# A change to a kernel

A Trainium2 kernel in raw Bass. Each change is traced through the code before it is run; then its result is given, and at the end why.

## The inputs

From the reference program:

~~~python
kernel_name = 'mk_vit_tower_d2_tok_img1024_r4_e45bf7'
~~~

The reference program's inputs, by name, type and shape:

~~~text
x: float32 [32, 3, 96, 96]
L0_tok_W_lin: float32 [256, 768]
L0_tok_b_lin: float32 [256]
L0_tok_class_token: float32 [1, 1, 256]
L0_tok_position_embeddings: float32 [1, 37, 256]
L0_attn_wq: float32 [16, 64, 256]
L0_attn_wk: float32 [16, 64, 256]
L0_attn_wv: float32 [16, 64, 256]
L0_attn_wo: float32 [256, 1024]
L0_ffn_w1: float32 [256, 1024]
L0_ffn_b1: float32 [1024]
L0_ffn_w2: float32 [1024, 256]
L0_ffn_b2: float32 [256]
L1_attn_Wq: float32 [256, 1024]
L1_attn_Wk: float32 [256, 1024]
L1_attn_Wv: float32 [256, 1024]
L1_attn_Wo: float32 [1024, 256]
L1_attn_bo: float32 [256]
L1_ffn_gate_weight: float32 [8, 256]
L1_ffn_w1: float32 [8, 1024, 256]
L1_ffn_b1: float32 [8, 1024]
L1_ffn_w2: float32 [8, 256, 1024]
L1_ffn_b2: float32 [8, 256]
~~~

## The kernel

This version passes the check below. Parts that the changes do not touch are left out, as marked.

~~~python
from contextlib import ExitStack
import concourse.bass as bass
from concourse import mybir
F32 = mybir.dt.float32
F32R = mybir.dt.float32r
BF16 = mybir.dt.bfloat16
I32 = mybir.dt.int32
ALU = mybir.AluOpType
ACT = mybir.ActivationFunctionType
AX_X = mybir.AxisListType.X
P = 128
B, C, IMG, PATCH = 32, 3, 96, 16
SIDE = IMG // PATCH
TOK = SIDE * SIDE + 1
D = 256
KD = D // P
KF = C * PATCH * PATCH // P
HEADS, DH = 16, 64
HD = HEADS * DH
KO = HD // P
FF = 1024
KH = FF // P
E = 8
TOPK = 4 * 256 * 6
NLOG = B * TOK * E
GI = 3
GW = GI * TOK + 1
NG = -(-B // GI)
NTOK = [min(GI, B - g * GI) * TOK for g in range(NG)]
T = (NG - 1) * GW + NTOK[-1]
VLAG = 2
LAG = 3
GC = 3
CW = GC * GW
NC = -(-NG // GC)
CHUNKS = [(c * CW, min(CW, T - c * CW)) for c in range(NC)]
MW = 2 * -(-T // (2 * NC))
MCHUNKS = [(c * MW, min(MW, T - c * MW)) for c in range(NC)]
GROUPS = [list(range(c * GC, min((c + 1) * GC, NG))) for c in range(NC)]
QH = 4
NQ = HEADS // QH
QUADS = [(c, g, t) for c in range(NC) for g in GROUPS[c] for t in range(NQ)]
EPS = 1e-5
UNIT = 256.0
MAGIC = 1.5 * 2.0 ** 23
KNOT = 64.0
MAGIC_KNOT = MAGIC * KNOT
BL = 32
BIG = 3.4028234663852886e38
S_POS = 0
S_CLS = S_POS + KD * TOK
S_BLIN = S_CLS + KD
S_BO = S_BLIN + KD
# ... lines 54 to 57 left out
S_GATE = S_B2M + KD * E
S_END = S_GATE + KD * E
SPLITS = 4
NP = KH * NC // 2
PIECE = KD * 1024
WSLOTS = 4
def vit_tower(nc, x, w_lin, weights, small, ident_in, mask_in, b1_in, out):
    with ExitStack() as ctx:
        def sb(name, shape, dt=F32):
            return ctx.enter_context(nc.sbuf_tensor(name, shape, dt))
        def sem(name):
            return ctx.enter_context(nc.semaphore(name))
# ... lines 70 to 74 left out
        work = sb("work", [P, HEADS, CW])
        vbuf = sb("vbuf", [P, 2, HD])
        probs = sb("probs", [P, 4, QH * GW])
        probsT = sb("probsT", [P, 2, QH * GW])
# ... lines 79 to 89 left out
        identb = sb("identb", [P, P], BF16)
        maskb = sb("maskb", [P, 2, QH, GW], BF16)
# ... lines 92 to 94 left out
        c_knot0 = sb("c_knot0", [P, 1])
        c_knot1 = sb("c_knot1", [P, 1])
        negmax = sb("negmax", [P, 4 * QH])
        maxes = sb("maxes", [P, 4 * QH])
        sums = sb("sums", [P, 4 * QH])
        rsum = sb("rsum", [P, 4 * QH])
        count = sb("count", [P, 2])
# ... lines 102 to 110 left out
        bank = {n: ctx.enter_context(nc.psum_tensor(n, [P, 512], F32))
                for n in ("D0", "D1", "S0", "S1", "T0", "T1", "O0", "O1")}
        BD = [bank["D0"], bank["D1"]]
        BS = [bank["S0"], bank["S1"]]
        BT = [bank["T0"], bank["T1"]]
        BO = [bank["O0"], bank["O1"]]
        BH = BD + BS
        small_in = sem("small_in")
        mats_in = sem("mats_in")
        raw_in = [sem("raw_in0"), sem("raw_in1")]
        patch_in = [sem(f"patch_in{n}") for n in range(NC - 1)]
# ... lines 122 to 140 left out
        qk_act = [sem(f"qk_act{n}") for n in range(2)]
# ... lines 142 to 144 left out
        s_mm = [sem(f"s_mm{n}") for n in range(2)]
        s_max = [sem(f"s_max{n}") for n in range(2)]
        s_exp = [sem(f"s_exp{n}") for n in range(2)]
# ... lines 148 to 150 left out
        t_dve = [sem(f"t_dve{n}") for n in range(2)]
        o_mm = [sem(f"o_mm{n}") for n in range(2)]
        o_high = [sem(f"o_high{n}") for n in range(2)]
        o_low = [sem(f"o_low{n}") for n in range(2)]
# ... lines 155 to 188 left out
        FIRST_W = 1 + NC
        NSTART = FIRST_W + 1
        NPIECE = FIRST_W + len(weights)
        def piece_split(i):
            return (start_split, i + 1) if i < NSTART else (pool_split, i - NSTART + 1)
        def piece_place(i):
            if i == 0:
                return [wslot[:, WSLOTS - 1, k, 0:KF * D] for k in range(2)]
            if i < FIRST_W:
                c = i - 1
                return [hid[:, c % 2, k, 0:KF * CHUNKS[c][1]] for k in range(2)]
            return [wslot[:, (i - FIRST_W) % WSLOTS, k, :] for k in range(2)]
        def piece_raw(i):
            if 2 <= i <= 3:
                n = KF * CW
                return work[:, :, :].rearrange("p m n -> p (m n)")[:, (i - 2) * n:(i - 2) * n + piece_size(i)]
            if i == 4:
                return vbuf[:, :, :].rearrange("p s n -> p (s n)")[:, 0:piece_size(i)]
            return raw[:, (i if i < 2 else i - 3) % 2, 0:piece_size(i)]
        def landed(eng, i):
            if 2 <= i <= 4:
                eng.wait_ge(patch_in[i - 2], 16)
            else:
                k = i if i < 2 else i - 3
                eng.wait_ge(raw_in[k % 2], 16 * (k // 2 + 1))
        def piece_size(i):
            return KF * D if i == 0 else KF * CHUNKS[i - 1][1] if i < FIRST_W else PIECE
# ... lines 216 to 226 left out
        W_QKVO = [0, 6]
        W_FF, W_MOE = 4, 10
        def weight(j, k, width):
            return wslot[:, j % WSLOTS, k, :].rearrange("p (a n) -> p a n", n=width)
        def wait_weight(eng, j):
            eng.wait_ge(*piece_split(FIRST_W + j))
        def heads(t):
            return [2 * QH * (t // 2) + t % 2 + 2 * i for i in range(QH)]
        def cols(g):
            return slice(g * GW, g * GW + NTOK[g])
# ... lines 237 to 246 left out
        def ff_rows(p, k):
            c, m = 2 * p // KH, 2 * p % KH
            return hid[:, c % 2, k, :].rearrange("p (m n) -> p m n", n=CW)[:, m:m + 2, 0:CHUNKS[c][1]]
        def moe_add(pool, e, c, dc):
            a, w = MCHUNKS[c]
            j = (e * NC + c) * KD + dc
            pool.wait_ge(m_y, j + 1)
            if j >= KD * NC:
                pool.wait_ge(h_moe, j - KD * NC + 1)
            nc.gpsimd.tensor_tensor(h[:, dc, a:a + w], h[:, dc, a:a + w], moe_y(j)[:, 0:w],
                                    ALU.add).then_inc(h_moe, 1)
        def moe_first(pool, j):
            c, dc = j // KD, j % KD
            a, w = MCHUNKS[c]
            pool.wait_ge(gb_act, c + 1)
            pool.wait_ge(m_y, j + 1)
            y = moe_y0(j)[:, 0:w]
            nc.gpsimd.tensor_tensor(y, y, moe_gate(0, c)[:, 0:w], ALU.mult).then_inc(y0_gated, 1)
            pool.wait_ge(y0_gated, j + 1)
            nc.gpsimd.tensor_tensor(h[:, dc, a:a + w], h[:, dc, a:a + w], y, ALU.add).then_inc(h_moe, 1)
        def moe_y0(j):
            return vbuf[:, j // 3, j % 3 * CW:(j % 3 + 1) * CW] if j < 6 else probs[:, j - 6, 0:CW]
        def moe_g(s):
            return work[:, s % 4, :]
        def moe_y(j):
            return work[:, 4 + j % 4, :]
        def moe_gate(e, c):
            return work[:, 8 + (e % 2) * NC + c, :]
        def heads_out(k, c, t, a, nt):
            m = QH * (t // 2)
            return hid[:, c % 2, k, :].rearrange("p (m n) -> p m n", n=CW)[:, m:m + QH, a:a + nt]
        def out_pair(pair, nt):
            return BO[pair % 2][:, 0:QH * GW].rearrange("p (m n) -> p m n", n=GW)[:, :, 0:nt]
        def quads(c):
            mine = [q for q in range(len(QUADS)) if QUADS[q][0] == c]
            tail = LAG + VLAG
            n = 2 * KO // tail
            steps = [(q, None, ()) for q in mine]
            for k in range(tail):
                ms = range(k * n, (k + 1) * n if k < tail - 1 else 2 * KO) if c + 1 < NC else ()
                steps.append((mine[-1] + 1 + k, k, ms))
            return mine, steps
        def qk_sides(l, c):
            if c == 0:
                sides = [(2 * l, i) for i in range(2 - l, NC)]
                return {5 * k: v for k, v in enumerate(sides)}, {5 * k + 4: v for k, v in enumerate(sides)}
            if c == 1:
                return {}, {}
            return {2 * KO - 4: (2 * l + 1, c - 2)}, {2 * KO - 1: (2 * l + 1, c - 2)}
        block = ctx.enter_context(nc.Block())
        @block.sync
        def _(sp):
            for i in range(NPIECE):
# ... lines 300 to 311 left out
                if 0 < i < FIRST_W:
                    dst = dst.rearrange("p (k n) -> p k n", k=KF)
                sp.dma_start(dst, src).then_inc(patch_in[i - 2] if 2 <= i <= 4 else raw_in[(i if i < 2 else i - 3) % 2], 16)
                if i == 1:
                    sp.dma_start(prm[:, :], small).then_inc(small_in, 16)
# ... lines 317 to 334 left out
            def split(i):
                pool.wait_ge(high_ready, i + 1)
                high, low = piece_place(i)
                nc.gpsimd.tensor_tensor(low, piece_raw(i), high.bitcast(F32), ALU.subtract).then_inc(pool_split, 1)
            def split_part(i, k):
                pool.wait_ge(high_ready, i + 1)
                high, low = piece_place(i)
                sl = slice(k * PIECE // SPLITS, (k + 1) * PIECE // SPLITS)
                nc.gpsimd.tensor_tensor(low[:, sl], piece_raw(i)[:, sl], high.bitcast(F32)[:, sl],
                                        ALU.subtract).then_inc(pool_split if k == SPLITS - 1 else pool_part, 1)
# ... lines 345 to 393 left out
        def _(pe):
            def hidden(slot, kk, a, w):
                return [hid[:, slot, k, kk * CW + a:kk * CW + a + w] for k in range(2)]
            def normed(kk, sl):
                return [xn[:, k, kk, sl] for k in range(2)]
# ... lines 399 to 409 left out
            NORMED = [h_set, h_attn[0], h_ff, h_attn[1]]
            def mean(n, c):
                a, w = CHUNKS[c]
                pe.wait_ge(NORMED[n], KD * (c + 1))
                if c >= 1:
                    pe.wait_ge(ln_xc[n], c)
                for k in range(KD):
                    mm = pe.matmul(BT[0][:, 0:w], mean_w[:, :], h[:, k, a:a + w],
                                   start=(k == 0), stop=(k == KD - 1))
                mm.then_inc(ln_mean[n], 1)
            def variance(n, c):
                a, w = CHUNKS[c]
                pe.wait_ge(ln_sq[n], c + 1)
                if c >= 1:
                    pe.wait_ge(ln_out[n], c)
                for k in range(KD):
                    mm = pe.matmul(BT[1][:, 0:w], mean_w[:, :], sq[:, k, 0:w],
                                   start=(k == 0), stop=(k == KD - 1))
                mm.then_inc(ln_var[n], 1)
            def attention(l, n):
                q_w, k_w, v_w, o_w = (W_QKVO[l] + i for i in range(4))
                def project_qk(c, ms):
                    if not ms:
                        return
                    a, w = CHUNKS[c]
                    means, variances = qk_sides(l, c)
                    if 0 in ms:
                        pe.wait_ge(ln_out[n], c + 1)
                    for m in ms:
                        j = 2 * KO * c + m
                        wj = (q_w, k_w)[m // KO]
                        if c == 0 and m % KO == 0:
                            wait_weight(pe, wj)
                        if m >= 4:
                            pe.wait_ge(qk_act[l], j - 3)
                        elif m < 2 and c >= 1:
                            pe.wait_ge((v_act, v_dve)[m][l], GROUPS[c - 1][-1] + 1)
                        elif c >= 1:
                            pe.wait_ge(s_exp[l], QH * (quads(c - 1)[0][-1] + m - 2))
                        elif m < 2 and l == 0:
                            pe.wait_ge(h_set, KD * (NC - 1) + m + 1)
                        elif l == 1 and c == 0:
                            pe.wait_ge(ff_t, KH * NC - 3 + m)
                        mc = m % KO
                        split_products(pe, BH[m % 4][:, 0:w],
                                       lambda i: [weight(wj, k, HD)[:, i, mc * P:(mc + 1) * P] for k in range(2)],
                                       lambda i: normed(i, slice(a, a + w)), KD, qk_mm[l])
                        if m in means:
                            if c >= 1:
                                pe.wait_ge(t_dve[l], quads(c - 1)[0][-1] + 1)
                            mean(*means[m])
                        if m in variances:
                            variance(*variances[m])
                def project_v(g):
                    if g == 0:
                        wait_weight(pe, v_w)
                    c = g // GC
                    for half in range(2):
                        if g == 0:
                            pe.wait_ge(qk_act[l], 2 * KO - 3 + half)
                        elif g % GC == 0:
                            pe.wait_ge(h_attn[l], KD * (c - 1) + half + 1)
                        else:
                            pe.wait_ge((v_act, v_dve)[half][l], g)
                        split_products(pe, BD[half][0:NTOK[g], :],
                                       lambda i: normed(i, cols(g)),
                                       lambda i: [weight(v_w, k, HD)[:, i, half * 512:(half + 1) * 512]
                                                  for k in range(2)], KD, v_mm[l])
                def scores(q):
                    c, g, t = QUADS[q]
                    nt, a = NTOK[g], g * GW - CHUNKS[c][0]
                    if q == 0:
                        pe.wait_ge(masks, 2)
                        pe.wait_ge(mats_in, 64)
                    if t == 0 and g % GC == 0:
                        pe.wait_ge(qk_act[l], 2 * KO * (c + 1))
                    if q >= 2:
                        pe.wait_ge(s_exp[l], QH * (q - 1))
                    bank4 = BS[q % 2][0:nt, 0:QH * GW].rearrange("p (h n) -> p h n", h=QH)[:, :, 0:nt]
                    pe.matmul(bank4, identb[0:nt, 0:nt], maskb[0:nt, l, :, 0:nt], start=True, stop=False,
                              skip_group_check=True)
                    r = DH * (t % 2)
                    for i, hd in enumerate(heads(t)):
                        mm = pe.matmul(BS[q % 2][0:nt, i * GW:i * GW + nt],
                                       work[r:r + DH, hd // 2, a:a + nt], work[r:r + DH, KO + hd // 2, a:a + nt],
                                       start=False, stop=(i == QH - 1), skip_group_check=True)
                    mm.then_inc(s_mm[l], 1)
                def transposes(q):
                    c, g, t = QUADS[q]
                    nt = NTOK[g]
                    pe.wait_ge(p_norm[l], q + 1)
                    if t == 0 and g % GC == 0 and qk_sides(l, c)[0]:
                        norm, chunk = list(qk_sides(l, c)[0].values())[-1]
                        pe.wait_ge(ln_out[norm], chunk + 1)
                    if q >= 2:
                        pe.wait_ge(t_dve[l], q - 1)
                    for i in range(QH):
                        mm = pe.transpose(BT[q % 2][0:nt, i * GW:i * GW + nt],
                                          probs[0:nt, q % 4, i * GW:i * GW + nt], ident[0:nt, 0:nt])
                    mm.then_inc(t_mm[l], 1)
                def values(q):
                    c, g, t = QUADS[q]
                    nt = NTOK[g]
                    pe.wait_ge(t_dve[l], q + 1)
                    if t == 0:
                        pe.wait_ge(v_act[l], g + 1)
                        pe.wait_ge(v_dve[l], g + 1)
                    if q >= 4:
                        pe.wait_ge(o_low[l], q // 2 - 1)
                    r = DH * (t % 2)
                    for i, hd in enumerate(heads(t)):
                        mm = pe.matmul(BO[q // 2 % 2][r:r + DH, i * GW:i * GW + nt],
                                       vbuf[0:nt, g % 2, hd * DH:(hd + 1) * DH],
                                       probsT[0:nt, q % 2, i * GW:i * GW + nt], start=True, stop=True,
                                       skip_group_check=True)
                    mm.then_inc(o_mm[l], 1)
                def project_out(c):
                    a, w = CHUNKS[c]
                    if c == 0:
                        wait_weight(pe, o_w)
                    pe.wait_ge(o_low[l], NQ // 2 * (GROUPS[c][-1] + 1))
                    for dc in range(KD):
                        if c + 1 < NC:
                            pe.wait_ge(qk_act[l], 2 * KO * (c + 2) - 3 + dc)
                        else:
                            pe.wait_ge((v_act, v_dve)[dc][l], NG)
                        split_products(pe, BD[dc][:, 0:w],
                                       lambda i: [weight(o_w, k, D)[:, i, dc * P:(dc + 1) * P] for k in range(2)],
                                       lambda i: hidden(c % 2, i, 0, w), KO, out_mm[l])
                project_qk(0, range(2 * KO))
                project_v(0)
                for c in range(NC):
                    mine, steps = quads(c)
                    for q, k, ms in steps:
                        project_qk(c + 1, ms)
                        if q in mine:
                            scores(q)
                            if q % NQ == 0 and q > 0:
                                project_v(q // NQ)
                        if q - LAG in mine:
                            transposes(q - LAG)
                        if q - LAG - VLAG in mine:
                            values(q - LAG - VLAG)
                    if c == NC - 1:
                        pe.wait_ge(t_dve[l], len(QUADS))
                        mean(2 * l + 1, NC - 2)
                    project_out(c)
# ... lines 557 to 611 left out
            def router():
                pe.wait_ge(params, 5)
                for g in range(NG):
                    pe.wait_ge(ln_out[3], g // GC + 1)
                    split_products(pe, BO[0][0:NTOK[g], g * E:(g + 1) * E],
                                   lambda i: normed(i, cols(g)),
                                   lambda i: [gateR[:, k, i * E:(i + 1) * E] for k in range(2)], KD,
                                   log_mm)
            def sum_counts(i):
                pe.wait_ge(cnt_ready, i + 1)
                pe.matmul(BT[1][:, 0:1], mean_w[:, :], count[:, i % 2:i % 2 + 1], start=True,
                          stop=True).then_inc(cnt_mm, 1)
# ... lines 624 to 690 left out
        def _(act):
            def high_part(i):
                landed(act, i)
                if place_free(i):
                    act.wait_ge(*place_free(i))
                nc.scalar.activation(piece_place(i)[0], piece_raw(i), ACT.Copy).then_inc(high_ready, 1)
# ... lines 697 to 700 left out
            def square(n, c):
                w = CHUNKS[c][1]
                act.wait_ge(ln_xc[n], c + 1)
                if c >= 1:
                    act.wait_ge(ln_var[n], c)
                nc.scalar.activation(sq[:, :, 0:w], xc[:, :, 0:w], ACT.Square).then_inc(ln_sq[n], 1)
            def inv_root(n, c):
                w = CHUNKS[c][1]
                act.wait_ge(ln_var[n], c + 1)
                if c >= 1:
                    act.wait_ge(ln_out[n], c)
                nc.scalar.activation(rt[:, 0:w], BT[1][:, 0:w], ACT.Ln,
                                     bias=c_eps[:, 0:1]).then_inc(ln_ln[n], 1)
                act.wait_ge(ln_ln[n], c + 1)
                nc.scalar.activation(rs[:, 0:w], rt[:, 0:w], ACT.Exp, scale=-0.5).then_inc(ln_rs[n], 1)
            def attention(l):
                def move_q(c, ms):
                    if not ms:
                        return
                    w = CHUNKS[c][1]
                    means, variances = qk_sides(l, c)
                    for m in ms:
                        act.wait_ge(qk_mm[l], 2 * KO * c + m + 1)
                        nc.scalar.activation(work[:, m, 0:w], BH[m % 4][:, 0:w], ACT.Copy).then_inc(qk_act[l], 1)
                        if l == 0 and c == 0 and m == 7:
                            high_part(FIRST_W + 3)
                        if m - 1 in means:
                            square(*means[m - 1])
                        if c == 0 and m in variances:
                            inv_root(*variances[m])
                def move_v(g):
                    act.wait_ge(v_mm[l], 2 * g + 1)
                    if g >= 2:
                        act.wait_ge(o_mm[l], NQ * (g - 1))
                    nc.scalar.activation(vbuf[0:NTOK[g], g % 2, 0:512], BD[0][0:NTOK[g], :],
                                         ACT.Copy).then_inc(v_act[l], 1)
                def exps(q):
                    c, g, t = QUADS[q]
                    nt = NTOK[g]
                    act.wait_ge(s_max[l], q + 1)
                    if q >= 4:
                        act.wait_ge(t_mm[l], q - 3)
                    for i in range(QH):
                        k = QH * (q % 4) + i
                        nc.scalar.activation(probs[0:nt, q % 4, i * GW:i * GW + nt],
                                             BS[q % 2][0:nt, i * GW:i * GW + nt], ACT.Exp,
                                             bias=negmax[0:nt, k:k + 1], scale=DH ** -0.5,
                                             accum_out=sums[0:nt, k:k + 1]).then_inc(s_exp[l], 1)
                def high_out(pair):
                    c, g, t = QUADS[2 * pair]
                    nt, a = NTOK[g], g * GW - CHUNKS[c][0]
                    act.wait_ge(o_mm[l], 2 * pair + 2)
                    if c >= 2:
                        act.wait_ge(out_mm[l], KD * (c - 1))
                    nc.scalar.activation(heads_out(0, c, t, a, nt), out_pair(pair, nt),
                                         ACT.Copy).then_inc(o_high[l], 1)
                move_q(0, range(2 * KO))
                move_v(0)
                for c in range(NC):
                    mine, steps = quads(c)
                    if c == NC - 1:
                        high_part(FIRST_W + W_QKVO[l] + 4)
                        high_part(FIRST_W + W_QKVO[l] + 5)
                    for q, k, ms in steps:
                        move_q(c + 1, ms)
                        if q in mine:
                            exps(q)
                            if q % NQ == 0 and q > 0:
                                move_v(q // NQ)
                        if q - LAG - VLAG in mine and (q - LAG - VLAG) % 2:
                            high_out((q - LAG - VLAG) // 2)
                    if c + 1 < NC:
                        for side in qk_sides(l, c + 1)[1].values():
                            inv_root(*side)
                square(2 * l + 1, NC - 2)
# ... lines 776 to 783 left out
            def ff_load(s):
                v = ff_bufs(s // 2)[0][:, s % 2, :]
                act.wait_ge(ff1_mm, s + 1)
                if s // 2 >= 3:
                    act.wait_ge(ff_z, s // 2 - 2)
                nc.scalar.activation(v, BH[s % 4][:, 0:CHUNKS[s // KH][1]], ACT.Identity,
                                     bias=c_magic[:, 0:1], scale=UNIT).then_inc(ff_t, 1)
            def ff_distance(p):
                v, a, y1, y0 = ff_bufs(p)
                act.wait_ge(ff_t, 2 * p + 2)
                if p >= 3:
                    act.wait_ge(ff_q, p - 2)
                nc.scalar.activation(a, v, ACT.Abs, bias=c_magic[:, 1:2]).then_inc(ff_abs, 1)
            def ff_knots(p):
                v, a, y1, y0 = ff_bufs(p)
                act.wait_ge(ff_knot, p + 1)
                if p >= 3:
                    act.wait_ge(ff_hid, 2 * (p - 2))
                nc.scalar.activation(y0, y1, ACT.Gelu, bias=c_knot0[:, 0:1], scale=-1.0 / UNIT).then_inc(ff_y0, 1)
                act.wait_ge(ff_frac, p + 1)
                act.wait_ge(ff_y0, p + 1)
                nc.scalar.activation(y1, y1, ACT.Gelu, bias=c_knot1[:, 0:1], scale=-1.0 / UNIT).then_inc(ff_y1, 1)
            def ff_high(p):
                c = 2 * p // KH
                act.wait_ge(ff_z, p + 1)
                if c >= 2:
                    act.wait_ge(ff2_mm, KD * (c - 1))
                nc.scalar.activation(ff_rows(p, 0), ff_bufs(p)[3], ACT.Identity,
                                     bias=c_magic[:, 1:2]).then_inc(ff_hi, 1)
# ... lines 813 to 835 left out
            def spread(e):
                for c, (a, w) in enumerate(MCHUNKS):
                    j = e * NC + c
                    act.wait_ge(gb_mm, j + 1)
                    if e >= 2:
                        act.wait_ge(m_y, KD * ((e - 2) * NC + c + 1))
                    nc.scalar.activation(moe_gate(e, c)[:, 0:w], BT[j % 2][:, 0:w], ACT.Copy).then_inc(gb_act, 1)
# ... lines 843 to 861 left out
        def _(dve):
            done = [0]
            def tick(ins):
                done[0] += 1
                ins.then_inc(dve_line, 1)
                return done[0]
            def link(ins):
                dve.wait_ge(dve_line, tick(ins))
# ... lines 870 to 882 left out
            def low_part(i):
                dve.wait_ge(high_ready, i + 1)
                high, low = piece_place(i)
                nc.vector.tensor_tensor(low, piece_raw(i), high.bitcast(F32), ALU.subtract).then_inc(start_split, 1)
# ... lines 887 to 897 left out
            def center(n, c):
                a, w = CHUNKS[c]
                dve.wait_ge(ln_mean[n], c + 1)
                if c >= 1:
                    dve.wait_ge(ln_out[n], c)
                elif n >= 1:
                    dve.wait_ge(ln_out[n - 1], NC)
                mean = BT[0][:, 0:w].rearrange("p (a n) -> p a n", a=1).to_broadcast([P, KD, w])
                nc.vector.tensor_tensor(xc[:, :, 0:w], h[:, :, a:a + w], mean,
                                        ALU.subtract).then_inc(ln_xc[n], 1)
            def finish(n, c):
                a, w = CHUNKS[c]
                dve.wait_ge(ln_rs[n], c + 1)
                r, t = rs[:, 0:w], rt[:, 0:w]
                link(nc.vector.tensor_tensor(t, r, r, ALU.mult))
                link(nc.vector.scalar_tensor_tensor(t, BT[1][:, 0:w], EPS, t, ALU.add, ALU.mult))
                link(nc.vector.tensor_scalar(t, t, -0.5, 1.5, ALU.mult, ALU.add))
                link(nc.vector.tensor_tensor(r, t, r, ALU.mult))
                x2 = xc[:, :, 0:w]
                rb = rs[:, 0:w].rearrange("p (a n) -> p a n", a=1).to_broadcast([P, KD, w])
                link(nc.vector.tensor_tensor(x2, x2, rb, ALU.mult))
                link(nc.vector.tensor_copy(xn[:, 0, :, a:a + w], x2))
                nc.vector.tensor_tensor(xn[:, 1, :, a:a + w], x2, xn[:, 0, :, a:a + w].bitcast(F32),
                                        ALU.subtract).then_inc(ln_out[n], 1)
# ... lines 922 to 931 left out
            def prepare():
                dve.wait_ge(mats_in, 64)
                nc.vector.tensor_copy(identb[:, :], ident[:, :]).then_inc(masks, 1)
                for l in range(2):
                    for i in range(QH):
                        ins = nc.vector.tensor_copy(maskb[:, l, i, :], maskf[:, l, :])
                ins.then_inc(masks, 1)
                dve.wait_ge(emb_mm, KD * NC)
                nc.vector.memset(
                    hid[:, :, :, :].rearrange("p s k (m n) -> p (s k m) n", n=GW)[:, :, GW - 1:GW].bitcast(F32), 0.0)
                dve.wait_ge(consts, 8)
                for row in (0, BL):
                    nc.vector.tensor_copy(b1r[row:row + 1, :], b1row[row:row + 1, :]).then_inc(b1_ready, 1)
                dve.wait_ge(b1_ready, 2)
                low = b1r[BL:BL + 1, :]
                nc.vector.tensor_tensor(low, b1row[BL:BL + 1, :], low.bitcast(F32), ALU.subtract).then_inc(b1_ready, 1)
            def attention(l):
                def move_v(g):
                    dve.wait_ge(v_mm[l], 2 * g + 2)
                    if g >= 2:
                        dve.wait_ge(o_mm[l], NQ * (g - 1))
                    nc.vector.tensor_copy(vbuf[0:NTOK[g], g % 2, 512:HD], BD[1][0:NTOK[g], :]).then_inc(v_dve[l], 1)
                def row_max(q):
                    c, g, t = QUADS[q]
                    nt = NTOK[g]
                    dve.wait_ge(s_mm[l], q + 1)
                    k = QH * (q % 4)
                    link(nc.vector.tensor_reduce(
                        maxes[0:nt, k:k + QH],
                        BS[q % 2][0:nt, 0:QH * GW].rearrange("p (h n) -> p h n", h=QH)[:, :, 0:nt], AX_X, ALU.max))
                    nc.vector.tensor_scalar(negmax[0:nt, k:k + QH], maxes[0:nt, k:k + QH], -DH ** -0.5, None,
                                            ALU.mult).then_inc(s_max[l], 1)
                def invert_sums(q):
                    c, g, t = QUADS[q]
                    nt, k = NTOK[g], QH * (q % 4)
                    dve.wait_ge(s_exp[l], QH * (q + 1))
                    nc.vector.reciprocal(rsum[0:nt, k:k + QH], sums[0:nt, k:k + QH]).then_inc(s_inv[l], 1)
                def move_t(q):
                    c, g, t = QUADS[q]
                    nt = NTOK[g]
                    dve.wait_ge(t_mm[l], q + 1)
                    if q >= 2:
                        dve.wait_ge(o_mm[l], q - 1)
                    nc.vector.tensor_copy(
                        probsT[0:nt, q % 2, :].rearrange("p (h n) -> p h n", h=QH)[:, :, 0:nt],
                        BT[q % 2][0:nt, 0:QH * GW].rearrange("p (h n) -> p h n", h=QH)[:, :, 0:nt],
                    ).then_inc(t_dve[l], 1)
                def low_out(pair):
                    c, g, t = QUADS[2 * pair]
                    nt, a = NTOK[g], g * GW - CHUNKS[c][0]
                    dve.wait_ge(o_high[l], pair + 1)
                    nc.vector.tensor_tensor(heads_out(1, c, t, a, nt), out_pair(pair, nt),
                                            heads_out(0, c, t, a, nt).bitcast(F32),
                                            ALU.subtract).then_inc(o_low[l], 1)
                def add_out(c):
                    a, w = CHUNKS[c]
                    for dc in range(KD):
                        dve.wait_ge(out_mm[l], KD * c + dc + 1)
                        if l == 0:
                            ins = nc.vector.tensor_tensor(h[:, dc, a:a + w], BD[dc][:, 0:w], h[:, dc, a:a + w],
                                                          ALU.add)
                        else:
                            ins = nc.vector.scalar_tensor_tensor(
                                h[:, dc, a:a + w], BD[dc][:, 0:w], prm[:, S_BO + dc:S_BO + dc + 1],
                                h[:, dc, a:a + w], ALU.add, ALU.add)
                        ins.then_inc(h_attn[l], 1)
# ... lines 998 to 1001 left out
                    prepare()
                move_v(0)
                for c in range(NC):
                    mine, steps = quads(c)
                    sides = list(qk_sides(l, c + 1)[0].values()) if c + 1 < NC else []
                    for q, k, ms in steps:
                        if q in mine:
                            row_max(q)
                        if q - LAG in mine:
                            move_t(q - LAG)
                        if q - 1 in mine:
                            invert_sums(q - 1)
                        if q in mine and q % NQ == 0 and q > 0:
                            move_v(q // NQ)
                        if sides and k == LAG + VLAG - 1:
                            center(*sides[0])
                        if q - LAG - VLAG in mine and (q - LAG - VLAG) % 2:
                            low_out((q - LAG - VLAG) // 2)
                    for side in sides:
                        finish(*side)
                    if c == NC - 1:
# ... lines 1023 to 1025 left out
            def ff_find(p):
# ... lines 1027 to 1032 left out
                nc.vector.scalar_tensor_tensor(a, kn, MAGIC_KNOT, a, ALU.subtract, ALU.subtract).then_inc(ff_frac, 1)
                nc.vector.tensor_scalar(v, v, MAGIC, None, ALU.max).then_inc(ff_pos, 1)
            def ff_interp(p):
                v, a, dy, y0 = ff_bufs(p)
                dve.wait_ge(ff_lin, p + 1)
                nc.vector.scalar_tensor_tensor(y0, y0, KNOT, a, ALU.mult, ALU.subtract).then_inc(ff_q, 1)
            def ff_round(p):
                v, a, dy, y0 = ff_bufs(p)
                dve.wait_ge(ff_q, p + 1)
                dve.wait_ge(ff_pos, p + 1)
                nc.vector.scalar_tensor_tensor(y0, y0, UNIT / KNOT, v, ALU.mult, ALU.add).then_inc(ff_z, 1)
            def ff_low(p):
                dve.wait_ge(ff_hi, p + 1)
                nc.vector.scalar_tensor_tensor(ff_rows(p, 1), ff_bufs(p)[3], MAGIC, ff_rows(p, 0).bitcast(F32),
                                               ALU.subtract, ALU.subtract).then_inc(ff_hid, 2)
# ... lines 1048 to 1078 left out
            attention(1)
            finish(3, 2)
            center(3, 3)
            dve.wait_ge(o_mm[1], len(QUADS))
            for t, value in ((logits, BIG), (keys, BIG), (gates, 0.0)):
                last = tick(nc.vector.memset(t, value))
            dve.wait_ge(dve_line, last)
            full = (NG - 1) * E
            def start_search():
                dve.wait_ge(log_mm, NG)
                link(nc.vector.tensor_copy(logits[0:NTOK[0], 0:full], BO[0][0:NTOK[0], 0:full]))
                link(nc.vector.tensor_copy(logits[0:NTOK[-1], full:], BO[0][0:NTOK[-1], full:NG * E]))
                link(nc.vector.memset(found[:, :], 0))
# ... lines 1092 to 1137 left out
            def moe_out(e, c):
                for dc in range(KD):
                    moe_out1(e, c, dc)
# ... lines 1141 to 1178 left out
    def rows(a):
        k = a.shape[0] // P
        return a.reshape(k, P, -1).transpose(1, 0, 2).reshape(P, -1)
# ... lines 1182 to 1208 left out
def kernel(**inputs):
# ... lines 1210 to 1213 left out
    args = {n: nc.dram_tensor(n, a.shape, F32, kind="ExternalInput").ap() for n, a in arrays.items()}
    out = nc.dram_tensor("out", (P, KD, T), F32, kind="ExternalOutput").ap()
# ... lines 1216 to 1223 left out
~~~

## The check

Each version is built for the chip and then run in the instruction-level simulator with its race detector on. The run must end, and the outputs must be finite and agree with the reference within bounds. A version can fail by a data race, a semaphore race, a deadlock, NaN or inf, wrong values, a read of memory that it has not written, or a refusal by the build. The simulator fills memory that was never written with NaN and refuses most reads of bytes that still belong to an earlier tile. The race detector takes semaphore waits and drains, with what follows from them, as order. Queue order serves between TensorE's matmuls and transposes, except in the row-tile case below; on another engine it does not order a compute instruction's write after an earlier compute instruction's read, whatever the distance. It also counts as data races, when nothing orders them, two engines on one PSUM bank and 32-partition quadrant, reads included; two matmuls from different row tiles of one tiling mode into one bank and quadrant; and two Pool instructions in which different Q7 cores both read or both write the same 16 partitions, the cores being counted from each operand's start partition. A wait on an engine's compute instruction covers its earlier compute instructions. Most reads of SBUF or PSUM bytes last written under another tensor's name are refused, padding included.

## Change 1, to the kernel above

~~~diff
--- before.py
+++ after.py
@@ -28,8 +28,6 @@
 NG = -(-B // GI)
 NTOK = [min(GI, B - g * GI) * TOK for g in range(NG)]
 T = (NG - 1) * GW + NTOK[-1]
-VLAG = 2
-LAG = 3
 GC = 3
 CW = GC * GW
 NC = -(-NG // GC)
@@ -40,6 +38,9 @@
 QH = 4
 NQ = HEADS // QH
 QUADS = [(c, g, t) for c in range(NC) for g in GROUPS[c] for t in range(NQ)]
+NU = NQ // 2
+PAIRS = [(c, g, u) for c in range(NC) for g in GROUPS[c] for u in range(NU)]
+TAIL = 2
 EPS = 1e-5
 UNIT = 256.0
 MAGIC = 1.5 * 2.0 ** 23
@@ -95,7 +96,6 @@
         c_knot0 = sb("c_knot0", [P, 1])
         c_knot1 = sb("c_knot1", [P, 1])
         negmax = sb("negmax", [P, 4 * QH])
-        maxes = sb("maxes", [P, 4 * QH])
         sums = sb("sums", [P, 4 * QH])
         rsum = sb("rsum", [P, 4 * QH])
         count = sb("count", [P, 2])
@@ -115,6 +115,7 @@
         BT = [bank["T0"], bank["T1"]]
         BO = [bank["O0"], bank["O1"]]
         BH = BD + BS
+        BSCORE = BS + [BO[1]]
         small_in = sem("small_in")
         mats_in = sem("mats_in")
         raw_in = [sem("raw_in0"), sem("raw_in1")]
@@ -272,20 +273,20 @@
             return work[:, 4 + j % 4, :]
         def moe_gate(e, c):
             return work[:, 8 + (e % 2) * NC + c, :]
-        def heads_out(k, c, t, a, nt):
-            m = QH * (t // 2)
+        def heads_out(k, c, u, a, nt):
+            m = QH * u
             return hid[:, c % 2, k, :].rearrange("p (m n) -> p m n", n=CW)[:, m:m + QH, a:a + nt]
-        def out_pair(pair, nt):
-            return BO[pair % 2][:, 0:QH * GW].rearrange("p (m n) -> p m n", n=GW)[:, :, 0:nt]
-        def quads(c):
-            mine = [q for q in range(len(QUADS)) if QUADS[q][0] == c]
-            tail = LAG + VLAG
-            n = 2 * KO // tail
-            steps = [(q, None, ()) for q in mine]
-            for k in range(tail):
-                ms = range(k * n, (k + 1) * n if k < tail - 1 else 2 * KO) if c + 1 < NC else ()
-                steps.append((mine[-1] + 1 + k, k, ms))
+        def out_pair(nt):
+            return BO[0][:, 0:QH * GW].rearrange("p (m n) -> p m n", n=GW)[:, :, 0:nt]
+        def pairs(c):
+            mine = [u for u in range(len(PAIRS)) if PAIRS[u][0] == c]
+            n = 2 * KO // TAIL
+            steps = [(u, ()) for u in mine]
+            for k in range(TAIL):
+                steps.append((mine[-1] + 1 + k, range(k * n, (k + 1) * n) if c + 1 < NC else ()))
             return mine, steps
+        def score_bank(q):
+            return BSCORE[q % 3]
         def qk_sides(l, c):
             if c == 0:
                 sides = [(2 * l, i) for i in range(2 - l, NC)]
@@ -445,7 +446,7 @@
                         elif m < 2 and c >= 1:
                             pe.wait_ge((v_act, v_dve)[m][l], GROUPS[c - 1][-1] + 1)
                         elif c >= 1:
-                            pe.wait_ge(s_exp[l], QH * (quads(c - 1)[0][-1] + m - 2))
+                            pe.wait_ge(s_exp[l], QH * (2 * pairs(c - 1)[0][-1] + m - 2))
                         elif m < 2 and l == 0:
                             pe.wait_ge(h_set, KD * (NC - 1) + m + 1)
                         elif l == 1 and c == 0:
@@ -456,7 +457,7 @@
                                        lambda i: normed(i, slice(a, a + w)), KD, qk_mm[l])
                         if m in means:
                             if c >= 1:
-                                pe.wait_ge(t_dve[l], quads(c - 1)[0][-1] + 1)
+                                pe.wait_ge(t_dve[l], 2 * pairs(c - 1)[0][-1] + 2)
                             mean(*means[m])
                         if m in variances:
                             variance(*variances[m])
@@ -475,24 +476,27 @@
                                        lambda i: normed(i, cols(g)),
                                        lambda i: [weight(v_w, k, HD)[:, i, half * 512:(half + 1) * 512]
                                                   for k in range(2)], KD, v_mm[l])
-                def scores(q):
-                    c, g, t = QUADS[q]
+                def scores(u):
+                    c, g, half = PAIRS[u]
                     nt, a = NTOK[g], g * GW - CHUNKS[c][0]
-                    if q == 0:
+                    if u == 0:
                         pe.wait_ge(masks, 2)
                         pe.wait_ge(mats_in, 64)
-                    if t == 0 and g % GC == 0:
+                    if half == 0 and g % GC == 0:
                         pe.wait_ge(qk_act[l], 2 * KO * (c + 1))
-                    if q >= 2:
-                        pe.wait_ge(s_exp[l], QH * (q - 1))
-                    bank4 = BS[q % 2][0:nt, 0:QH * GW].rearrange("p (h n) -> p h n", h=QH)[:, :, 0:nt]
-                    pe.matmul(bank4, identb[0:nt, 0:nt], maskb[0:nt, l, :, 0:nt], start=True, stop=False,
-                              skip_group_check=True)
-                    r = DH * (t % 2)
-                    for i, hd in enumerate(heads(t)):
-                        mm = pe.matmul(BS[q % 2][0:nt, i * GW:i * GW + nt],
-                                       work[r:r + DH, hd // 2, a:a + nt], work[r:r + DH, KO + hd // 2, a:a + nt],
-                                       start=False, stop=(i == QH - 1), skip_group_check=True)
+                    if u >= 1:
+                        pe.wait_ge(s_exp[l], QH * (2 * u - 1))
+                    for r in range(2):
+                        bank4 = score_bank(2 * u + r)[0:nt, 0:QH * GW].rearrange("p (h n) -> p h n", h=QH)[:, :, 0:nt]
+                        pe.matmul(bank4, identb[0:nt, 0:nt], maskb[0:nt, l, :, 0:nt], start=True, stop=False,
+                                  skip_group_check=True)
+                    for i in range(QH):
+                        for r in range(2):
+                            m = QH * half + i
+                            rows = slice(r * DH, (r + 1) * DH)
+                            mm = pe.matmul(score_bank(2 * u + r)[0:nt, i * GW:i * GW + nt],
+                                           work[rows, m, a:a + nt], work[rows, KO + m, a:a + nt],
+                                           start=False, stop=(i == QH - 1), skip_group_check=True)
                     mm.then_inc(s_mm[l], 1)
                 def transposes(q):
                     c, g, t = QUADS[q]
@@ -507,27 +511,28 @@
                         mm = pe.transpose(BT[q % 2][0:nt, i * GW:i * GW + nt],
                                           probs[0:nt, q % 4, i * GW:i * GW + nt], ident[0:nt, 0:nt])
                     mm.then_inc(t_mm[l], 1)
-                def values(q):
-                    c, g, t = QUADS[q]
+                def values(u):
+                    c, g, half = PAIRS[u]
                     nt = NTOK[g]
-                    pe.wait_ge(t_dve[l], q + 1)
-                    if t == 0:
+                    pe.wait_ge(t_dve[l], 2 * u + 2)
+                    if half == 0:
                         pe.wait_ge(v_act[l], g + 1)
                         pe.wait_ge(v_dve[l], g + 1)
-                    if q >= 4:
-                        pe.wait_ge(o_low[l], q // 2 - 1)
-                    r = DH * (t % 2)
-                    for i, hd in enumerate(heads(t)):
-                        mm = pe.matmul(BO[q // 2 % 2][r:r + DH, i * GW:i * GW + nt],
-                                       vbuf[0:nt, g % 2, hd * DH:(hd + 1) * DH],
-                                       probsT[0:nt, q % 2, i * GW:i * GW + nt], start=True, stop=True,
-                                       skip_group_check=True)
+                    if u >= 1:
+                        pe.wait_ge(o_low[l], u)
+                    for i in range(QH):
+                        for r in range(2):
+                            hd = 2 * (QH * half + i) + r
+                            mm = pe.matmul(BO[0][r * DH:(r + 1) * DH, i * GW:i * GW + nt],
+                                           vbuf[0:nt, g % 2, hd * DH:(hd + 1) * DH],
+                                           probsT[0:nt, r, i * GW:i * GW + nt], start=True, stop=True,
+                                           skip_group_check=True)
                     mm.then_inc(o_mm[l], 1)
                 def project_out(c):
                     a, w = CHUNKS[c]
                     if c == 0:
                         wait_weight(pe, o_w)
-                    pe.wait_ge(o_low[l], NQ // 2 * (GROUPS[c][-1] + 1))
+                    pe.wait_ge(o_low[l], NU * (GROUPS[c][-1] + 1))
                     for dc in range(KD):
                         if c + 1 < NC:
                             pe.wait_ge(qk_act[l], 2 * KO * (c + 2) - 3 + dc)
@@ -539,17 +544,18 @@
                 project_qk(0, range(2 * KO))
                 project_v(0)
                 for c in range(NC):
-                    mine, steps = quads(c)
-                    for q, k, ms in steps:
+                    mine, steps = pairs(c)
+                    for u, ms in steps:
                         project_qk(c + 1, ms)
-                        if q in mine:
-                            scores(q)
-                            if q % NQ == 0 and q > 0:
-                                project_v(q // NQ)
-                        if q - LAG in mine:
-                            transposes(q - LAG)
-                        if q - LAG - VLAG in mine:
-                            values(q - LAG - VLAG)
+                        if u in mine:
+                            scores(u)
+                        if u - 2 in mine:
+                            values(u - 2)
+                        if u in mine and u % NU == 0 and u > 0:
+                            project_v(u // NU)
+                        if u - 1 in mine:
+                            transposes(2 * (u - 1))
+                            transposes(2 * (u - 1) + 1)
                     if c == NC - 1:
                         pe.wait_ge(t_dve[l], len(QUADS))
                         mean(2 * l + 1, NC - 2)
@@ -721,7 +727,8 @@
                     means, variances = qk_sides(l, c)
                     for m in ms:
                         act.wait_ge(qk_mm[l], 2 * KO * c + m + 1)
-                        nc.scalar.activation(work[:, m, 0:w], BH[m % 4][:, 0:w], ACT.Copy).then_inc(qk_act[l], 1)
+                        nc.scalar.activation(work[:, m, 0:w], BH[m % 4][:, 0:w], ACT.Copy,
+                                             scale=DH ** -0.5 if m < KO else 1.0).then_inc(qk_act[l], 1)
                         if l == 0 and c == 0 and m == 7:
                             high_part(FIRST_W + 3)
                         if m - 1 in means:
@@ -731,7 +738,7 @@
                 def move_v(g):
                     act.wait_ge(v_mm[l], 2 * g + 1)
                     if g >= 2:
-                        act.wait_ge(o_mm[l], NQ * (g - 1))
+                        act.wait_ge(o_mm[l], NU * (g - 1))
                     nc.scalar.activation(vbuf[0:NTOK[g], g % 2, 0:512], BD[0][0:NTOK[g], :],
                                          ACT.Copy).then_inc(v_act[l], 1)
                 def exps(q):
@@ -743,32 +750,34 @@
                     for i in range(QH):
                         k = QH * (q % 4) + i
                         nc.scalar.activation(probs[0:nt, q % 4, i * GW:i * GW + nt],
-                                             BS[q % 2][0:nt, i * GW:i * GW + nt], ACT.Exp,
-                                             bias=negmax[0:nt, k:k + 1], scale=DH ** -0.5,
+                                             score_bank(q)[0:nt, i * GW:i * GW + nt], ACT.Exp,
+                                             bias=negmax[0:nt, k:k + 1],
                                              accum_out=sums[0:nt, k:k + 1]).then_inc(s_exp[l], 1)
-                def high_out(pair):
-                    c, g, t = QUADS[2 * pair]
+                def high_out(u):
+                    c, g, half = PAIRS[u]
                     nt, a = NTOK[g], g * GW - CHUNKS[c][0]
-                    act.wait_ge(o_mm[l], 2 * pair + 2)
+                    act.wait_ge(o_mm[l], u + 1)
                     if c >= 2:
                         act.wait_ge(out_mm[l], KD * (c - 1))
-                    nc.scalar.activation(heads_out(0, c, t, a, nt), out_pair(pair, nt),
+                    nc.scalar.activation(heads_out(0, c, half, a, nt), out_pair(nt),
                                          ACT.Copy).then_inc(o_high[l], 1)
                 move_q(0, range(2 * KO))
                 move_v(0)
                 for c in range(NC):
-                    mine, steps = quads(c)
+                    mine, steps = pairs(c)
                     if c == NC - 1:
                         high_part(FIRST_W + W_QKVO[l] + 4)
                         high_part(FIRST_W + W_QKVO[l] + 5)
-                    for q, k, ms in steps:
+                    for u, ms in steps:
                         move_q(c + 1, ms)
-                        if q in mine:
-                            exps(q)
-                            if q % NQ == 0 and q > 0:
-                                move_v(q // NQ)
-                        if q - LAG - VLAG in mine and (q - LAG - VLAG) % 2:
-                            high_out((q - LAG - VLAG) // 2)
+                        if u in mine:
+                            exps(2 * u)
+                        if u - 2 in mine:
+                            high_out(u - 2)
+                        if u in mine:
+                            exps(2 * u + 1)
+                            if u % NU == 0 and u > 0:
+                                move_v(u // NU)
                     if c + 1 < NC:
                         for side in qk_sides(l, c + 1)[1].values():
                             inv_root(*side)
@@ -949,18 +958,17 @@
                 def move_v(g):
                     dve.wait_ge(v_mm[l], 2 * g + 2)
                     if g >= 2:
-                        dve.wait_ge(o_mm[l], NQ * (g - 1))
+                        dve.wait_ge(o_mm[l], NU * (g - 1))
                     nc.vector.tensor_copy(vbuf[0:NTOK[g], g % 2, 512:HD], BD[1][0:NTOK[g], :]).then_inc(v_dve[l], 1)
                 def row_max(q):
                     c, g, t = QUADS[q]
                     nt = NTOK[g]
-                    dve.wait_ge(s_mm[l], q + 1)
+                    dve.wait_ge(s_mm[l], q // 2 + 1)
                     k = QH * (q % 4)
-                    link(nc.vector.tensor_reduce(
-                        maxes[0:nt, k:k + QH],
-                        BS[q % 2][0:nt, 0:QH * GW].rearrange("p (h n) -> p h n", h=QH)[:, :, 0:nt], AX_X, ALU.max))
-                    nc.vector.tensor_scalar(negmax[0:nt, k:k + QH], maxes[0:nt, k:k + QH], -DH ** -0.5, None,
-                                            ALU.mult).then_inc(s_max[l], 1)
+                    nc.vector.tensor_reduce(
+                        negmax[0:nt, k:k + QH],
+                        score_bank(q)[0:nt, 0:QH * GW].rearrange("p (h n) -> p h n", h=QH)[:, :, 0:nt], AX_X, ALU.max,
+                        negate=True).then_inc(s_max[l], 1)
                 def invert_sums(q):
                     c, g, t = QUADS[q]
                     nt, k = NTOK[g], QH * (q % 4)
@@ -971,17 +979,17 @@
                     nt = NTOK[g]
                     dve.wait_ge(t_mm[l], q + 1)
                     if q >= 2:
-                        dve.wait_ge(o_mm[l], q - 1)
+                        dve.wait_ge(o_mm[l], q // 2)
                     nc.vector.tensor_copy(
                         probsT[0:nt, q % 2, :].rearrange("p (h n) -> p h n", h=QH)[:, :, 0:nt],
                         BT[q % 2][0:nt, 0:QH * GW].rearrange("p (h n) -> p h n", h=QH)[:, :, 0:nt],
                     ).then_inc(t_dve[l], 1)
-                def low_out(pair):
-                    c, g, t = QUADS[2 * pair]
+                def low_out(u):
+                    c, g, half = PAIRS[u]
                     nt, a = NTOK[g], g * GW - CHUNKS[c][0]
-                    dve.wait_ge(o_high[l], pair + 1)
-                    nc.vector.tensor_tensor(heads_out(1, c, t, a, nt), out_pair(pair, nt),
-                                            heads_out(0, c, t, a, nt).bitcast(F32),
+                    dve.wait_ge(o_high[l], u + 1)
+                    nc.vector.tensor_tensor(heads_out(1, c, half, a, nt), out_pair(nt),
+                                            heads_out(0, c, half, a, nt).bitcast(F32),
                                             ALU.subtract).then_inc(o_low[l], 1)
                 def add_out(c):
                     a, w = CHUNKS[c]
@@ -1002,21 +1010,25 @@
                     prepare()
                 move_v(0)
                 for c in range(NC):
-                    mine, steps = quads(c)
+                    mine, steps = pairs(c)
                     sides = list(qk_sides(l, c + 1)[0].values()) if c + 1 < NC else []
-                    for q, k, ms in steps:
-                        if q in mine:
-                            row_max(q)
-                        if q - LAG in mine:
-                            move_t(q - LAG)
-                        if q - 1 in mine:
-                            invert_sums(q - 1)
-                        if q in mine and q % NQ == 0 and q > 0:
-                            move_v(q // NQ)
-                        if sides and k == LAG + VLAG - 1:
+                    for u, ms in steps:
+                        if u in mine:
+                            row_max(2 * u)
+                            row_max(2 * u + 1)
+                            invert_sums(2 * u)
+                        if u - 1 in mine:
+                            move_t(2 * (u - 1))
+                        if sides and u == mine[-1] + TAIL:
                             center(*sides[0])
-                        if q - LAG - VLAG in mine and (q - LAG - VLAG) % 2:
-                            low_out((q - LAG - VLAG) // 2)
+                        if u - 2 in mine:
+                            low_out(u - 2)
+                        if u - 1 in mine:
+                            move_t(2 * (u - 1) + 1)
+                        if u in mine:
+                            invert_sums(2 * u + 1)
+                            if u % NU == 0 and u > 0:
+                                move_v(u // NU)
                     for side in sides:
                         finish(*side)
                     if c == NC - 1:
~~~

### Trace

1. Hunks in order.
- Constants: VLAG and LAG go; NU, PAIRS and TAIL come.
- SBUF: `maxes` goes.
- Banks: `BSCORE = BS + [BO[1]]`, so O1 becomes a third score bank.
- Helpers: `heads_out` takes a half, `out_pair` always uses O0, and `pairs` and `score_bank` replace `quads`.
- PE `project_qk`: the s_exp and t_dve counts.
- PE `scores`: two quads per call, one s_mm increment per pair.
- PE `values`: two quads per call, one o_mm increment per pair, waiting on o_low.
- PE `project_out` count and the step loop.
- ACT: q scaled by DH**-0.5, `exps` without scale, o_mm counts in `move_v` and `high_out`, loop order.
- DVE: `row_max` in one instruction with negate, o_mm counts in `move_v` and `move_t`, `low_out`, loop order.

2. Sizes. TOK = 37, GW = 112, NG = 11, NC = 4, NTOK = 111 ten times and then 74. GROUPS are [0,1,2], [3,4,5], [6,7,8], [9,10]. QUADS has 44 entries and PAIRS has 22. Chunks hold 6, 6, 6 and 4 pairs. Quad 2u+r has t = 2*half+r, and the old `heads(t)` gives hd = 2*(QH*half+i)+r, which is what the new `scores` and `values` use. The head mapping agrees.

3. Can `scores(u)` overwrite a bank still being read? It writes banks (2u)%3 and (2u+1)%3, last used by quads 2u-3 and 2u-2. `pe.wait_ge(s_exp[l], QH * (2 * u - 1))` covers exps through quad 2u-2, and each exp followed its row_max. For u = 7, quads 14 and 15 use O1 and S0, last used by 11 and 12; the wait of 52 covers 12. Closed.

4. Do different row tiles meet in one bank? Within a call r=0 always writes bank 2u%3 and r=1 writes (2u+1)%3, which differ. The next use of a bank by the other row tile follows the s_exp wait. The mask matmul has K = 111 or 74, another tiling mode. The one increment sits on the last matmul; the Trainium skill (TensorE: Matmul & The Clock Gate) says matmuls complete in program order, so a single increment on the last one is sound. Closed.

5. `project_qk` reuses S0 and S1. For c=1 the last pair is 5: m=2 waits 4*10 = 40, through quad 9, the last on S0; m=3 waits 44, through quad 10, the last on S1. For chunk 2 the last pair is 11: quads 21 and 22, again S0 and S1. Twelve quads per chunk keep the modulo aligned. The first `scores` of the next chunk waits `qk_act[l], 2 * KO * (c + 1)`, so move_q has finished reading.

6. Is O1 free when quad 2 writes it? Its printed earlier uses were attention outputs; any use in embed or ff_down is left out. The means of qk_sides(l, 0) wait on h_set or h_ff for the last chunk, so a consumer feeding h has finished before the scores. No fault is visible.

7. `values(u)` into O0. Column tiles at partitions 0 and 64 use separate quadrants, and every matmul has start=True without accumulation. `pe.wait_ge(o_low[l], u)` waits for low_out(u-1), which itself waited for o_high. Both probsT slots are read; `move_t(q)` waits `o_mm[l], q // 2`, so quads 2u and 2u+1 wait for pair u-1. These new counts match one increment per pair.

8. Steady step u for a cycle. PE: scores(u), values(u-2), project_v, transposes 2u-2 and 2u-1. ACT: exps(2u), high_out(u-2), exps(2u+1). DVE: both row_max, invert_sums(2u), move_t(2u-2), low_out(u-2), move_t(2u-1), invert_sums(2u+1).
- values(u-2) needs t_dve 2u-2, through move_t(2u-3), from step u-1; and low_out(u-3), also from step u-1.
- transposes(2u-1) needs t_dve 2u-2 and a normalise fed by invert_sums(2u-1), both from step u-1 (normalise is left out).
- exps(2u+1) needs t_mm 2u-2, from PE's step u-1.
No cycle appears.

9. Tail of chunk 1, u = 12 and 13. In step 12 PE issues m 0..7, values(10), transposes 22 and 23; DVE does move_t(22), low_out(10), move_t(23). In step 13 the mean at m=12 waits `2 * pairs(c - 1)[0][-1] + 2` = 24, met by move_t(23). center runs at u = 11+TAIL = 13, before low_out(11); square at m=13 and variance at m=15 follow. values(11) comes afterwards. No cycle here.

10. Slot reuse. negmax slot q%4 is rewritten by row_max after s_mm of its pair, which followed exps through 2u-2. sums is rewritten after s_max, which comes after invert_sums(q-4) on DVE. probs waits t_mm q-3. vbuf: move_v(g) waits `NU * (g - 1)`, so both pairs of group g-2 are finished. All ordered.

11. Values. The scale 1/8 on q is a power of two, hence exact. The mask now enters unscaled; its values are in left-out lines, and for a 0 / large-negative mask it only masks harder. `tensor_reduce` with negate=True supplies -max of the scaled scores as the bias; ACTIVATE computes func(scale*in+bias), so Copy with a scale is legal. Whether negate acts on the result is not stated by the Trainium skill; the name suggests so.

12. Other readers of the semaphores whose rate changed. s_mm: only row_max, changed to q // 2 + 1. o_low and o_high: already per pair. o_mm: move_v on both engines, high_out and move_t are changed. One more wait remains in the printed DVE program after `attention(1)`, `finish(3, 2)` and `center(3, 3)`:
`dve.wait_ge(o_mm[1], len(QUADS))`.
No hunk touches it. Does o_mm[1] reach 44?

13. The increment is `mm.then_inc(o_mm[l], 1)` at the end of `values(u)`, outside both loops. The PE loop calls it when `u - 2 in mine`: 6+6+6+4 = 22 calls per layer. Before the change `values(q)` ran 44 times, matching len(QUADS), and high_out's old `2 * pair + 2` agrees that this was the sole rate. After the change o_mm[1] stops at 22, and the wait asks for 44.

14. Consequence. DVE stops before the memsets of logits, keys and gates, so `start_search` and the later search never run. PE cannot supply further o_mm increments, as its attention loop has ended. The wait is unconditional on every schedule.

15. Weighing. Banks, slots and the new loop order close by steps 3 to 10, with no race found before layer 1 ends. The stale count in step 12 is certain: DVE waits for ever on o_mm[1] at 22 of 44. The forecast is a hang.

Verdict before the run: it deadlocks (chance of passing: 2 in 100).

### Result

The version deadlocked.

~~~text
DeadlockException: Deadlock detected!
simulate(): machine quiescent with 37 timeline(s) still parked — deadlock:
  core 0 I-11932: parked on SemWait { wait: SyncWait { sync_type: semaphore, id: 171, ant_name: Some("o_mm1"), wait_mode: sem_ge_imm, wait_value: Some(44), wait_reg: None }, receive_overhead_ns: 7 }
  core 0 I-432: parked on SemWait { wait: SyncWait { sync_type: semaphore, id: 107, ant_name: Some("high_ready"), wait_mode: sem_ge_imm, wait_value: Some(18), wait_reg: None }, receive_overhead_ns: 35 }
  core 0 I-4667: parked on SemWait { wait: SyncWait { sync_type: semaphore, id: 145, ant_name: Some("ln_out3"), wait_mode: sem_ge_imm, wait_value: Some(4), wait_reg: None }, receive_overhead_ns: 29 }
[cut]
~~~

## Trying a fix

Steps 12 to 14 found it. The parked SemWait on o_mm1 with wait_value 44 is `dve.wait_ge(o_mm[1], len(QUADS))`, while 22 calls of `values` supply 22. The repair must ask for len(PAIRS). The waits on high_ready 18 and ln_out3 4 likely follow; the message is cut.

~~~diff
--- before.py
+++ after.py
@@ -1092,5 +1092,5 @@
             finish(3, 2)
             center(3, 3)
-            dve.wait_ge(o_mm[1], len(QUADS))
+            dve.wait_ge(o_mm[1], len(PAIRS))
             for t, value in ((logits, BIG), (keys, BIG), (gates, 0.0)):
                 last = tick(nc.vector.memset(t, value))
~~~

The last `values` call raises o_mm[1] to 22, so the wait is met and still covers every attention matmul before the memsets. Waits on t_dve keep len(QUADS), since `move_t` still runs 44 times. The remaining risk is a stale count or bank use in left-out lines, above all around O1 after attention, or the unscaled mask, which the deadlock could have hidden. Chance of passing: 77 in 100.

The patched version passed the check.

The run confirms the count: the kernel now ends and its outputs agree; no chip ran it. The patch cures the fault and gives up nothing of the change. The forecast's "still covers every attention matmul" is too wide: PE issues `project_out(3)` after the last `values`, so this wait does not cover it. The cause's link to the other two parked waits is a guess at left-out lines. The other hunks were not tested singly.

## Why change 1 failed

A `wait_ge` passes only once its count is reached, which follows from the code and the message. Before the change, `values(q)` incremented once per quad, so `len(QUADS)` was the full total. A chip would hang too: the Trainium skill (Debugging Trainium Hangs) lists unsatisfiable semaphore waits as a cause. No chip run is shown.

The trace in hindsight. The forecast was right. Steps 12 and 13 decided it, and both hold.

Step 6 rested on left-out uses of O1, step 8 on a left-out normalise, and step 11 on unseen mask values and the meaning of `negate`. The patched version differs only in the wait's count and passes, so in the simulator the new loop order, the third score bank, the unscaled mask and the negated maximum together gave no failure for this check's inputs. The chip's behaviour in those places was not run.

To carry over. When a change merges work so that a semaphore rises once per pair instead of once per item, search every wait on that semaphore, including those outside the rewritten functions, and recompute each threshold as the number of increments made, at the new rate, up to the work that the wait must follow.
